# A change to a kernel

A Trainium2 kernel in raw Bass. Each change is traced through the code before it is run; then its result is given, and at the end why.

## The inputs

The reference program's inputs, by name, type and shape:

~~~text
x: float32 [12500, 64]
src: int32 [212500]
dst: int32 [212500]
edge_attr_64: float32 [212500, 64]
L0_gnn_W: float32 [64]
L1_gnn_W1_l: float32 [128, 64]
L1_gnn_b1: float32 [128]
L1_gnn_W1_r: float32 [128, 64]
L1_gnn_W2_l: float32 [64, 128]
L1_gnn_b2: float32 [64]
L1_gnn_W2_r: float32 [64, 128]
L2_gnn_W_fc: float32 [64, 64]
L2_gnn_W_fcr: float32 [64, 64]
L2_gnn_loop_W: float32 [64, 64]
L3_gnn_W: float32 [64, 64]
L3_gnn_b: float32 [64]
~~~

## The kernel

This version passes the check below. Parts that the changes do not touch are left out, as marked.

~~~python
import itertools
import numpy as np
import concourse.bass as bass
from concourse import mybir
from contextlib import ExitStack
P = 128
N, F, E, HID = 12500, 64, 212500, 128
T = -(-N // P)
SEGL = 228
NS = 9
TJ = T + NS
TK = T + NS + 1
CH = 8
GE = CH * P
G = -(-E // GE)
# ... lines 16 to 22 left out
BL = 6
SB = BL * P
STEPS = 140
HL = STEPS * SB
# ... lines 27 to 31 left out
XR = 4
# ... lines 33 to 36 left out
KL = KC // P
FIRST = 128
PAD = 16383
GPK = KC // GE
GP = G // GPK
C = G * CH
ROW = TK * P
# ... lines 44 to 50 stand in the diff
GCK = G // CKP
INFL = 4
FWD_T = 28
FWD_N = STEPS // FWD_T
BWD_N = STEPS // (T - FWD_T)
PARTS = tuple(itertools.pairwise((0, 25, 50, 74, T)))
TERMS = ((0, 0), (0, 1), (1, 0), (1, 1), (2, 0), (2, 1), (3, 0), (3, 1))
# ... lines 58 to 64 stand in the diff
assert G % (2 * SG) == 0 and T % UT == 0 and 0 < LEAD and HL >= G2 * GE and TK == NC * CK and TK * P < PAD + 1 and G % CKP == 0
assert E <= KC * P and G * GE <= KC * P and N < PAD and KC == 1 << LK and KC * P == 1 << NK and GP <= P
assert FWD_N * FWD_T == STEPS and BWD_N * (T - FWD_T) == STEPS and BWD_N == 2
def gnn_kernel(nc, x, first_row, first_dst, dst_blk, dst_cols, src_cols, src_keys, dst_keys, ea2, w0, w1, b1, w2, b2, wfcr, wfc,
               wfc_t, loop_w, w3b, out):
    fp32, bf16, fp16, i32, u32 = mybir.dt.float32, mybir.dt.bfloat16, mybir.dt.float16, mybir.dt.int32, mybir.dt.uint32
    i16, u8 = mybir.dt.int16, mybir.dt.uint8
# ... lines 72 to 76 left out
    with ctx:
        def sb(name, shape, dt=fp32):
            return ctx.enter_context(nc.sbuf_tensor(name, shape, dt))
        def sem(name):
            return ctx.enter_context(nc.semaphore(name))
# ... lines 82 to 87 left out
        pm_d = dram("pm_d", (STEPS, P, SB))
        gate_d = dram("gate_d", (2, HL + 64), bf16)
# ... lines 90 to 94 left out
        u = sb("u", [P, UB], u8)
# ... lines 96 to 108 left out
        ident = sb("ident", [P, P])
# ... lines 110 to 118 left out
        wbd = sb("wbd", [P, P])
# ... lines 120 to 129 left out
        carry = sb("carry", [P, 1])
# ... lines 131 to 133 left out
        aggs = batch[:, 0:2 * B7 * (F + 2)].rearrange("p (b t c) -> p b t c", b=2, t=B7)
        mean7, var7, sd7, rs7 = [sb(n, [P, B7]) for n in ("mean7", "var7", "sd7", "rs7")]
        def at(a, n, dt=fp32):
            return u[:, a:a + n].bitcast(dt)
        cat, hT, hidT = [at(a * B7 * P * 4, B7 * P * 4) for a in range(3)]
        cat = cat.rearrange("p (b j) -> p b j", j=P)
        raw0 = at(R0AT, U0 * CW, u8).rearrange("p (s e) -> p s e", s=U0)
# ... lines 141 to 152 stand in the diff
        OHAT = EXAT + XR * CH * F3 * 4
        ohf = [at(OHAT + a * CH * P * 4, CH * P * 4).rearrange("p (k e) -> p k e", k=CH) for a in range(2)]
        assert OHAT + 2 * CH * P * 4 <= UB
        wk = [at(a * KC * 4, KC * 4) for a in range(7)]
        keys = wk[0:2]
        posn = wk[2]
        src_k, dst_k = wk[3].bitcast(i32), wk[4].bitcast(i32)
        fa = [spare[0][:, a * 2304:a * 2304 + KC] for a in range(4)]
        eqs = spare[0][:, 0:KC + 1]
        segs, vrow = fa[1], fa[2]
        bits = spare[0][:, 4 * 2304:4 * 2304 + 896]
        fb = [spare[1][:, a * 2048:a * 2048 + KC] for a in range(4)]
        assert 4 * 2304 + 896 <= TJ * TW // 2
# ... lines 166 to 172 stand in the diff
        wide = ctx.enter_context(nc.psum_tensor("wide", [P, 4 * 512], fp32))
        fixed = wide[:, 1536:2048]
        flip = [ctx.enter_context(nc.psum_tensor(f"flip{i}", [P, 512], fp32))[:, :] for i in range(2)]
        four = [wide[:, a * 512:(a + 1) * 512] for a in range(4)]
        eh = [wide[:, h * 1024:h * 1024 + SB] for h in range(2)]
        s_sqr, s_term, s_sq = sem("s_sqr"), sem("s_term"), sem("s_sq")
        s_const, s_settled, s_in, s_prep, s_zero = sem("s_const"), sem("s_settled"), sem("s_in"), sem("s_prep"), sem("s_zero")
        s_cnt, s_wz = sem("s_cnt"), sem("s_wz")
        s_din, s_gate, s_carry, s_dcol = sem("s_din"), sem("s_gate"), sem("s_carry"), sem("s_dcol")
        k_in, k_step, k_tp, k_cp, k_e, l_tp, l_cp = [sem(n) for n in "k_in k_step k_tp k_cp k_e l_tp l_cp".split()]
        clr = [sem(f"clr{i}") for i in range(INFL)]
        cleared, clr_b = sem("cleared"), sem("clr_b")
        scat = [sem(f"scat{i}") for i in range(INFL)]
        scat_done = sem("scat_done")
        ld0 = [sem(f"ld0_{i}") for i in range(U0)]
        ld1 = [sem(f"ld1_{i}") for i in range(U1)]
        cv0 = [sem(f"cv0_{i}") for i in range(2)]
        cv1 = [sem(f"cv1_{i}") for i in range(2)]
        s_row = sem("s_row")
# ... lines 192 to 203 stand in the diff
        s_z, s_out = sem("s_z"), sem("s_out")
        landed = [sem(f"landed{i}") for i in range(SLOTS)]
        staged = [sem(f"staged{i}") for i in range(2)]
        exl = [sem(f"exl{i}") for i in range(XR)]
        s3 = {n: sem(f"{n}_3") for n in ("rows_ready slots_free oh_ready oh_free sums_ready sums_used step var root "
                                         "ex_free more_ready more_free").split()}
        NIN = 15
        NCONST = 17 + NK - LK
        NB = BL // 2
# ... lines 213 to 217 left out
        ACT_AT = {1: ((0, 4), (0, 6), (0, 8), (1, 4)), 2: ((0, 5), (0, 7), (0, 8)), 4: ((0, 4), (0, 8), (1, 4))}
        PE_AT = {1: (3, 5, 7), 2: (4, 6), 4: (3, 7)}
        def used(p):
            return used0 if p == 0 else used1
        def read(p):
            return read0 if p == 0 else read1
        def ring_of(p):
# ... lines 225 to 233 stand in the diff
                eng.wait_ge(used(p), q - nr + 1)
            copy(ring[:, q % nr, :], raw[:, q % nu, :]).then_inc(made[me], 1)
        def ends(p):
            return {0: (0, T * NC), 1: (0, 2 * T * NC), 2: (0, 2 * T * NC), 4: (2 * T * NC, 3 * T * NC)}[p]
        def ahead(p):
            return LA0 if p == 0 else LA1
        def conv_first(eng, copy, me, p):
            for q in range(ends(p)[0], ends(p)[0] + ahead(p)):
                conv(eng, copy, me, p, q)
        def conv_at(eng, copy, me, p, t, c):
            q = serial(p, t, c) + ahead(p)
            if q < ends(p)[1]:
                conv(eng, copy, me, p, q)
# ... lines 247 to 265 left out
        def _(dve):
            V = nc.vector
            steps = [0]
            def link(ins):
                steps[0] += 1
                ins.then_inc(s_prep, 1)
                dve.wait_ge(s_prep, steps[0])
                return steps[0]
# ... lines 274 to 276 left out
            link(V.tensor_tensor(bv, bv, ident[:, :].unsqueeze(1).to_broadcast([P, NK - LK, P]), ALU.mult))
# ... lines 278 to 280 left out
            link(V.tensor_tensor(sgm[:, 1:NK - LK], sg[:, 0:NK - LK - 1], sg[:, 1:NK - LK], ALU.mult))
# ... lines 282 to 299 left out
            def flip_signs(n, b):
                dve.wait_ge(k_step, ksteps[0])
                kstep(V.tensor_scalar(keys[1 - n % 2], keys[n % 2], sgm[:, b:b + 1], None, ALU.mult))
# ... lines 303 to 322 left out
            marks["last"] = link(V.tensor_scalar(last[0:1, 1:T + 1], flip[1][0:1, 0:T], 1.0, -1.0, ALU.max, ALU.add))
            dve.wait_ge(s_wz, 1)
            link(V.tensor_copy(wzu[:, F:2 * F], flip[0][0:F, 0:F]))
# ... lines 326 to 351 left out
            link(V.tensor_tensor(wk[3], eqs[:, 0:KC], posn, ALU.mult))
            link(V.tensor_tensor(wk[4], posn, wk[3], ALU.subtract))
# ... lines 354 to 356 left out
            link(V.tensor_scalar(wk[4], eqs[:, 1:KC + 1], -1.0, 1.0, ALU.mult, ALU.add))
            link(V.scalar_tensor_tensor(em, hi, float(PAD + FIRST), wk[4], ALU.is_lt, ALU.mult))
            link(V.scalar_tensor_tensor(count, posn, 1.0, start, ALU.add, ALU.subtract))
            link(V.tensor_tensor(Y, count, em, ALU.mult))
            link(V.tensor_scalar(hiC, hi, float(FIRST + T * P - 1), None, ALU.min))
            link(V.tensor_tensor(wk[4], vrow, lo, ALU.subtract))
            link(V.tensor_tensor(wk[5], wk[4], ov, ALU.mult))
            link(V.tensor_tensor(wk[4], wk[5], lo, ALU.add))
            link(V.tensor_tensor(wk[5], wk[4], posn, ALU.subtract))
            link(V.tensor_tensor(wk[4], wk[5], em, ALU.mult))
            link(V.tensor_tensor(keyA[:, 0::2], wk[4], posn, ALU.add))
            link(V.scalar_tensor_tensor(wk[4], hiC, basep[:, 0:1], em, ALU.subtract, ALU.mult))
            link(V.tensor_scalar(keyA[:, 1::2], wk[4], basep[:, 0:1], None, ALU.add))
            link(V.scalar_tensor_tensor(wk[4], vrow, float(FIRST), hiC, ALU.add, ALU.subtract))
            link(V.tensor_tensor(wk[5], wk[4], ov, ALU.mult))
            link(V.tensor_tensor(wk[4], wk[5], hiC, ALU.add))
            link(V.scalar_tensor_tensor(wk[5], wk[4], -float(FIRST), posn, ALU.add, ALU.subtract))
            link(V.tensor_tensor(wk[4], wk[5], em, ALU.mult))
            link(V.scalar_tensor_tensor(keyB[:, 1::2], wk[4], float(FIRST), posn, ALU.add, ALU.add))
            link(V.scalar_tensor_tensor(wk[4], lo, basep[:, 1:2], em, ALU.subtract, ALU.mult))
# ... lines 377 to 382 left out
            def cell(i):
# ... lines 384 to 391 left out
                link(V.scalar_tensor_tensor(sum_, il, float(TK), it, ALU.mult, ALU.add))
                link(V.scalar_tensor_tensor(row, ot, float(ROW), sum_, ALU.mult, ALU.add))
# ... lines 394 to 399 left out
            marks["gate"] = link(V.tensor_scalar(gate_b[:, :, 0:GSB + 1], gate_b[:, :, 0:GSB + 1], -1.0, BIG, ALU.add, ALU.mult))
            def per_node(col, a, b):
                return col[:, a:b].unsqueeze(2).to_broadcast([P, b - a, F])
            def centre(n):
                a, b = PARTS[n]
                link(V.tensor_reduce(has[:, a:b], xs[:, a:b, :], AX.X, ALU.add))
                marks["centre", n] = link(V.scalar_tensor_tensor(hk[:, a:b, :], per_node(has, a, b), -1.0 / F,
                                                                 xs[:, a:b, :], ALU.mult, ALU.add))
            def variance(n):
                a, b = PARTS[n]
                dve.wait_ge(s_sqr, n + 1)
                marks["var", n] = link(V.tensor_reduce(dinv[:, a:b], h0[:, a:b, :], AX.X, ALU.add))
            def scaled(n):
# ... lines 413 to 415 left out
                link(V.scalar_tensor_tensor(hk[:, a:b, :], hk[:, a:b, :], 0.0, per_node(dinv, a, b), ALU.max, ALU.mult))
                marks["h", n] = link(V.tensor_tensor(h0[:, a:b, :], hk[:, a:b, :],
                                                     w0s[:, :].unsqueeze(1).to_broadcast([P, b - a, F]), ALU.mult))
            def second(n):
                a, b = PARTS[n]
                dve.wait_ge(s_term, marks["term", n, 0])
                marks["rest", n] = link(V.tensor_tensor(h0[:, a:b, :], h0[:, a:b, :], tb0[:, a:b, 0:F], ALU.subtract))
            def third(n):
                a, b = PARTS[n]
                dve.wait_ge(s_term, marks["term", n, 1])
                marks["tab", 0] = link(V.tensor_tensor(tb0[:, a:b, 2 * F:F3], h0[:, a:b, :], tb0[:, a:b, F:2 * F], ALU.subtract))
# ... lines 427 to 457 left out
            def norm(xv, o):
                link(V.tensor_reduce(mean7[:, :], xv, AX.X, ALU.add))
                link(V.scalar_tensor_tensor(cen[:, :, :], each(mean7[:, :]), -1.0 / F, xv, ALU.mult, ALU.add))
                link(V.tensor_tensor(sq[:, :, :], cen[:, :, :], cen[:, :, :], ALU.mult))
# ... lines 462 to 465 left out
                link(V.scalar_tensor_tensor(o, cen[:, :, :], 0.0, each(rs7[:, :]), ALU.max, ALU.mult))
            def split(hv, to, m):
                link(V.tensor_copy(rows7(to, m), hv))
                link(V.tensor_tensor(cen[:, :, :], hv, rows7(to, m), ALU.subtract))
                link(V.tensor_copy(rows7(to, m, F, 2 * F), cen[:, :, :]))
                return link(V.tensor_tensor(rows7(to, m, 2 * F, F3), cen[:, :, :], rows7(to, m, F, 2 * F), ALU.subtract))
            def sums_out(p, t, counts=None):
                m, b = t // B7 % 2, t % B7
                dve.wait_ge(used(p), serial(p, t + 1))
                if counts is not None:
                    link(V.tensor_copy(counts, bank[t % 2][:, F3:WC]))
                V.tensor_reduce(aggs[:, m, b, 0:F], three(bank[t % 2][:, 0:F3]), AX.X, ALU.add).then_inc(read(p), 1)
                if b == B7 - 1:
# ... lines 479 to 515 stand in the diff
                for c in range(NC):
                    conv_at(dve, V.tensor_copy, 1, 0, t, c)
                    if c == 0 and t:
                        sums_out(0, t - 1, has[:, t - 1:t])
                        if t % B7 == 0:
                            tail0(t // B7 - 1)
                    if t < FWD_T:
                        if c % 2 == 0:
                            fwd(t * FWD_N + c // 2)
                    elif c == 1:
                        if st == 0:
                            dve.wait_ge(s_carry, 32)
# ... lines 528 to 542 left out
            link(V.tensor_scalar(nhas[:, :], has[:, :], -1.0, 1.0, ALU.mult, ALU.add))
            for h in range(2):
                dve.wait_ge(b_st[h], 32 * (STEPS // 2))
            def tail1(m):
                link(V.tensor_tensor(cat[:, :, 0:F], aggs[:, m % 2, :, 0:F], each(column(dinv, m * B7)), ALU.mult))
# ... lines 548 to 551 left out
            def rest1(m):
                dve.wait_ge(t_free[0], 6 * (m + 1))
                link(V.tensor_tensor(rows7(xs, m), rows7(xs, m), lin[:, :, F:2 * F], ALU.add))
                marks["tab", 2, m] = split(lin[:, :, 0:F], tab[0], m)
                marks["rest", 0, m] = marks["tab", 2, m]
            def layer(p, tail, rest):
                if p != 2:
                    conv_first(dve, V.tensor_copy, 1, p)
                for t in range(T):
                    m = t // B7 - 1
                    for c in range(NC):
# ... lines 563 to 573 left out
            def tail2(m):
                link(V.tensor_tensor(sq[:, :, :], aggs[:, m % 2, :, 0:F], each(column(dinv, m * B7)), ALU.mult))
# ... lines 576 to 578 left out
            def rest2(m):
                dve.wait_ge(t_free[1], 4 * (m + 1))
                link(V.tensor_tensor(cen[:, :, :], lin[:, :, F:2 * F], each(column(has, m * B7)), ALU.mult))
                link(V.tensor_tensor(sq[:, :, :], lin[:, :, 0:F], each(column(nhas, m * B7)), ALU.mult))
# ... lines 583 to 594 left out
            def product(g):
                dve.wait_ge(s3["rows_ready"], g + 1)
                V.tensor_tensor(exr[:, ds(g % XR, 1), :, 2 * F:F3].rearrange("p o k c -> p (o k) c"),
                                exr[:, ds(g % XR, 1), :, 0:F].rearrange("p o k c -> p (o k) c"),
                                ring3[:, ds(g % SLOTS, 1), :, :].rearrange("p o k c -> p (o k) c"),
                                ALU.mult).then_inc(s3["slots_free"], 1)
            def build_f(t, a):
                base = fixed[:, a % 4 * P:(a % 4 + 1) * P].unsqueeze(1).to_broadcast([P, CH // 2, P])
                def visit(g, v, first):
                    if not first:
                        product(g)
                    for half in range(2):
                        k = half * (CH // 2)
                        if first:
                            dve.wait_ge(s3["oh_free"], t * 2 + (half + 1))
                        else:
                            dve.wait_ge(s3["more_free"], g * 2 + (half - 1))
# ... lines 612 to 628 left out
            with dve.Fori(0, TURNS) as i:
                ga = hots(i, 0, load_last(dve, i * UT))
                for a in range(UT):
# ... lines 632 to 638 left out
                    if a7 == B7 - 1:
# ... lines 640 to 645 left out
                        chain(s3, base, 4, V.tensor_tensor(sq[:, :, :], cen[:, :, :], hrow[:, :, :], ALU.mult))
# ... lines 647 to 652 left out
                        chain(s3, base, 8, V.scalar_tensor_tensor(cen[:, :, :], each(mean7[:, :]), -1.0 / F, seven(xs, m),
                                                                  ALU.mult, ALU.add))
                        chain(s3, base, 9, V.tensor_tensor(sq[:, :, :], cen[:, :, :], cen[:, :, :], ALU.mult))
# ... lines 656 to 661 left out
                        chain(s3, base, 11, V.scalar_tensor_tensor(hrow[:, :, :], cen[:, :, :], 0.0, each(rs7[:, :]), ALU.max, ALU.mult))
                        settle(dve)
                        chain(s3, base, 12, V.tensor_copy(seven(tab[0], m), hrow[:, :, :]))
                        chain(s3, base, 13, V.tensor_tensor(cen[:, :, :], hrow[:, :, :], seven(tab[0], m), ALU.subtract))
                        settle(dve)
                        chain(s3, base, 14, V.tensor_copy(seven(tab[0], m, F, 2 * F), cen[:, :, :]))
                        chain(s3, base, 15, V.tensor_tensor(seven(tab[0], m, 2 * F, F3), cen[:, :, :],
                                                            seven(tab[0], m, F, 2 * F), ALU.subtract))
# ... lines 670 to 672 left out
            def rest4(m):
                dve.wait_ge(t_free[2], 3 * (m + 1))
                link(V.tensor_tensor(cen[:, :, :], lin[:, :, 0:F], each(rs7[:, :]), ALU.mult))
# ... lines 676 to 678 left out
        def _(pool):
            pool.memset(ident[:, :], 0.0).then_inc(s_const, 1)
# ... lines 681 to 684 left out
            pool.memset(wbd[:, :], 0.0).then_inc(s_const, 1)
# ... lines 686 to 692 left out
            pool.affine_select(out=ident[:, :], in_=ident[:, :], compare_op=ALU.not_equal, fill=1.0, base=0,
# ... lines 694 to 720 left out
            def scatter(i, g):
                if i == 0 and g % GCK == 0:
                    k = g // GCK
                    if k < CKP - 1:
                        pool.wait_ge(cleared, pool.value_load(ckt[0:1, k:k + 1], min_val=0, max_val=T - 1) + 1)
                        settle(pool)
                    else:
                        pool.wait_ge(cleared, T)
                if g >= INFL:
                    pool.wait_ge(scat[g % INFL], CH * 16 * (i * (G // INFL) + g // INFL))
                    pool.sem_inc(scat_done, 1)
                for k in range(CH):
                    c = g * CH + k
                    put(i, idx[i][:, c:c + 1], val[:, c:c + 1]).then_inc(scat[g % INFL], 16)
            def scattered(i):
                for g in range(G - INFL, G):
                    pool.wait_ge(scat[g % INFL], CH * 16 * (i * (G // INFL) + g // INFL + 1))
                    pool.sem_inc(scat_done, 1)
            pool.wait_ge(s_prep, marks["cell", 0])
            for g in range(G):
                if g == GREP:
                    repeated(0, tab[0], 0)
                scatter(0, g)
            scattered(0)
            repeated(1, tab[1], 0)
            pool.wait_ge(clr_b, 16 * T)
            for g in range(G // 2):
                scatter(1, g)
            repeated(2, tab[0], 0)
            for g in range(G // 2, G):
                scatter(1, g)
            scattered(1)
            pool.wait_ge(s_z, 16 * NBAT)
            for g in range(G):
                slot, st = g % SLOTS, g // SG % 2
                if g % SG == 0:
# ... lines 757 to 767 left out
        def _(sp):
            sp.dma_start(src_k, src_keys).then_inc(k_in, 16)
            sp.dma_start(dst_k, dst_keys).then_inc(k_in, 16)
            sp.dma_start(w0s[:, :], w0.partition_broadcast(P)).then_inc(s_in, 16)
# ... lines 772 to 774 left out
            sp.dma_start(b2s[:, :], b2.partition_broadcast(P)).then_inc(s_in, 16)
# ... lines 776 to 781 left out
            sp.dma_start(wbd[0:F, 0:F], wfcr).then_inc(s_in, 16)
            sp.dma_start(wbd[F:P, F:P], wfcr).then_inc(s_in, 16)
            def clear(i, tile):
                return sp.dma_start(grid[i][tile].rearrange("p (r e) -> p r e", e=CW),
                                    zt[:, :].unsqueeze(1).to_broadcast([P, NC, CW]))
            sp.wait_ge(s_zero, 1)
            for n in range(T):
                if n >= INFL:
                    sp.wait_ge(clr[n % INFL], 16 * (n // INFL))
                    sp.sem_inc(cleared, 1)
                clear(0, n).then_inc(clr[n % INFL], 16)
# ... lines 793 to 810 stand in the diff
            sp.wait_ge(scat_done, G)
            sp.dma_start(dcol_i, dst_cols).then_inc(s_dcol, 16)
            for p in (1, 2):
                for n in range(T):
                    for c in range(NC):
                        load(p, n, c)
            def load_stage(n):
                sp.dma_start(stage[:, n % 2, :], src_cols[:, n * SG * CH:(n + 1) * SG * CH]).then_inc(staged[n % 2], 16)
            def load_ex(g):
                half, k = (0, g) if g < G2 else (1, G - 1 - g)
                sp.dma_start(exr[:, g % XR, :, 0:2 * F],
                             ex_d[half, LEAD + k * GE:LEAD + (k + 1) * GE, :].rearrange("(k p) c -> p k c", p=P)
# ... lines 823 to 825 left out
            sp.wait_ge(used1, 2 * T * NC)
# ... lines 827 to 843 left out
            for n in range(T):
                for c in range(NC):
# ... lines 846 to 848 left out
        def _(act):
            S = nc.scalar
            act.dma_start(dst_b, dst_blk).then_inc(s_din, 16)
            act.wait_ge(s_const, NCONST)
            for i in range(2 * (NK - LK)):
                n = marks["turn", i][1]
                for k in range(4):
                    act.wait_ge(k_tp, i * 4 + k + 1)
                    S.activation(keys[1 - n % 2].rearrange("p (q c) -> p c q", c=KL)[:, 4 * k:4 * k + 4, :],
                                 four[k].rearrange("p (c q) -> p c q", c=4), ACT.Copy).then_inc(k_cp, 1)
            for j in range(12):
                act.wait_ge(l_tp, j + 1)
                col = colT[j // 4]
                S.activation(col.rearrange("p (n b) -> p b n", b=KL)[:, j % 4 * 4:j % 4 * 4 + 4, :],
                             wide[:, (j % 3) * 512:(j % 3) * 512 + 4 * GP].rearrange("p (b n) -> p b n", b=4),
                             ACT.Copy).then_inc(l_cp, 1)
            act.wait_ge(s_prep, marks["gate"])
            for h in range(2):
                act.dma_start(gate_d[h, 0:HL].rearrange("(b e) -> b e", e=GSB), gate_b[:, h, 0:GSB]).then_inc(s_gate, 16)
                act.dma_start(gate_d[h, HL:HL + 1].rearrange("(o e) -> o e", o=1),
                              gate_b[GB - 1:GB, h, GSB:GSB + 1]).then_inc(s_gate, 16)
            def squares(n):
                a, b = PARTS[n]
                act.wait_ge(s_prep, marks["centre", n])
                S.activation(h0[:, a:b, :], hk[:, a:b, :], ACT.Square).then_inc(s_sqr, 1)
            def roots(n):
                a, b = PARTS[n]
                act.wait_ge(s_prep, marks["var", n])
                S.activation(nhas[:, a:b], dinv[:, a:b], ACT.Sqrt, bias=epsc[:, :], scale=1.0 / F).then_inc(s_sq, 1)
            def term(n, c):
                a, b = PARTS[n]
                act.wait_ge(s_prep, marks["rest" if c else "h", n])
                S.activation(tb0[:, a:b, c * F:(c + 1) * F], h0[:, a:b, :], ACT.Copy).then_inc(s_term, 1)
# ... lines 882 to 888 left out
            squares(3)
            roots(2)
            term(0, 1)
            term(1, 0)
            roots(3)
            term(1, 1)
            term(2, 0)
# ... lines 896 to 912 stand in the diff
                    rooted[0] += 1
                    act.wait_ge(s_var, rooted[0])
                    S.activation(sd7[:, :], var7[:, :], ACT.Sqrt, bias=epsc[:, :], scale=1.0 / F).then_inc(s_root, 1)
                else:
                    act.wait_ge(s["var"], m + 1)
                    S.activation(sd7[:, :], var7[:, :], ACT.Sqrt, bias=epsc[:, :], scale=1.0 / F).then_inc(s["root"], 1)
            def copied(to, of):
                return S.activation(to, of, ACT.Copy)
            def keep_rows(table, m):
# ... lines 922 to 942 stand in the diff
                    act.wait_ge(b_st[h], 32 * (st // 2))
                for j in range(NB):
                    act.wait_ge(b_full, st * NB + j + 1)
                    S.activation(exo[h][:, :, 4 * j:4 * j + 4, :],
                                 flip[(st * NB + j) % 2].rearrange("p (m a c) -> p a m c", m=4, a=2),
                                 ACT.Copy).then_inc(b_free, 1)
                act.wait_ge(b_free, (st + 1) * NB)
# ... lines 950 to 960 stand in the diff
                for c in range(NC):
                    conv_at(act, copied, 0, 0, t, c)
                    if c == 0 and t and t % B7 == 0:
                        root()
                    if c == 0 and t % B7 == 1 and t > 1:
                        act.wait_ge(s_prep, marks["tab", 1, t // B7 - 1])
                        keep_rows(tab[1], t // B7 - 1)
                    if t < FWD_T:
                        if c % 2 == 0:
# ... lines 970 to 982 stand in the diff
                        maxima(st + 1)
                    if c == 4:
                        exps(st + 1)
                    if c == 5:
                        turned_out(st)
                    if c == 6 and st + 2 < STEPS:
                        maxima(st + 2)
# ... lines 990 to 994 left out
            for h in range(2):
                act.wait_ge(b_st[h], 32 * (STEPS // 2))
            def turned1(m):
                if m:
                    act.wait_ge(s_prep, marks["rest", 0, m - 1])
                for c, (a, n) in enumerate(FOUR):
                    act.wait_ge(t_full[0], m * 6 + c + 1)
                    S.activation(hT[:, a * P:(a + n) * P], flip[c][:, 0:n * P], ACT.Copy).then_inc(t_free[0], 1)
            def hidden1(m):
                for c, (a, n) in enumerate(FOUR):
                    act.wait_ge(t_full[0], m * 6 + c + 3)
                    S.activation(hidT[:, a * P:(a + n) * P], flip[c][:, 0:n * P], ACT.Relu,
                                 bias=b1s[:, :], scale=1.0).then_inc(t_free[0], 1)
            def outs1(m):
                for c, (a, n) in enumerate(FOUR):
                    act.wait_ge(t_full[0], m * 6 + c + 5)
                    S.activation(lin[:, a:a + n, :].rearrange("p b j -> p (b j)"), flip[c][:, 0:n * P],
                                 ACT.Copy).then_inc(t_free[0], 1)
# ... lines 1013 to 1015 left out
            def turned2(m):
                root()
                for c, (a, n) in enumerate(FOUR):
                    act.wait_ge(t_full[1], m * 4 + c + 1)
                    S.activation(hT[0:F, a * P:(a + n) * P], flip[c][0:F, 0:n * P], ACT.Copy).then_inc(t_free[1], 1)
            def outs2(m):
# ... lines 1022 to 1024 left out
                for c, (a, n) in enumerate(FOUR):
                    act.wait_ge(t_full[1], m * 4 + c + 3)
                    S.activation(lin[:, a:a + n, :].rearrange("p b j -> p (b j)"), flip[c][:, 0:n * P],
                                 ACT.Copy).then_inc(t_free[1], 1)
# ... lines 1029 to 1031 left out
            def turned4(m):
                for c, (a, n) in enumerate(FOUR):
                    act.wait_ge(t_full[2], m * 3 + c + 1)
                    S.activation(hT[0:F1, a * P:(a + n) * P], flip[c][0:F1, 0:n * P], ACT.Copy).then_inc(t_free[2], 1)
            def outs4(m):
# ... lines 1037 to 1039 left out
                S.activation(lin[:, :, 0:F], flip[0][:, 0:B7 * F].rearrange("p (b c) -> p b c", c=F),
                             ACT.Copy).then_inc(t_free[2], 1)
# ... lines 1042 to 1044 left out
            def layer(p, *parts):
                if p != 2:
                    conv_first(act, copied, 0, p)
                for t in range(T):
                    m = t // B7 - 1
                    for c in range(NC):
# ... lines 1051 to 1064 left out
        def _(pe):
            M = nc.tensor.matmul
            TP = nc.tensor.transpose
            pe.wait_ge(s_const, NCONST)
            pe.wait_ge(s_prep, marks["below"])
            for a in range(GPK):
                mm = M(flip[1][0:1, 0:T], ones[0:GP, 0:1], below[:, a, :], start=(a == 0), stop=(a == GPK - 1))
            mm.then_inc(s_cnt, 1)
            M(flip[0][0:F, 0:F], wts[:, :], lws[:, :], start=True, stop=True).then_inc(s_wz, 1)
            for i in range(2 * (NK - LK)):
                done, n = marks["turn", i]
                pe.wait_ge(k_step, done)
                for k in range(4):
                    for j in range(4):
                        mm = TP(four[k][:, j * P:(j + 1) * P], keys[n % 2][:, 4 * k + j::KL], ident[:, :])
                    mm.then_inc(k_tp, 1)
            done, n = marks["sorted"]
            K = keys[n % 2]
            pe.wait_ge(k_step, done)
            pe.wait_ge(s_prep, marks["code"])
            for j in range(12):
                if j >= 3:
                    pe.wait_ge(l_cp, j - 2)
                of = (fb[2], fb[3], keys[1 - n % 2])[j // 4]
                for b in range(4):
# ... lines 1090 to 1108 stand in the diff
                    w = st * NB + j
                    if w >= 2:
# ... lines 1111 to 1123 stand in the diff
                    if t == 0:
                        if j == T:
                            pe.wait_ge(s_ovf, 16 * NS * OVF[p])
                        elif p in (1, 2) and j < T and j % B7 == 0:
                            pe.wait_ge(s_prep, marks["tab", p, j // B7])
                    mm = M(bank[t % 2][:, 0:width], ring[:, q % nr, (j - c * CK) * P:(j - c * CK + 1) * P], table[:, j, 0:width],
                           start=j == 0, stop=j == TJ - 1)
                mm.then_inc(used(p), 1)
            pe.wait_ge(s_prep, marks["tab", 0])
            for t in range(T):
                st = (t - FWD_T) * 2
                for c in range(NC):
                    if t < FWD_T:
                        if c % 2 == 0:
                            fwd(t * FWD_N + c // 2)
# ... lines 1139 to 1147 left out
            def layer(p, width, table, *parts):
                for t in range(T):
                    m = t // B7 - 1
                    for c in range(NC):
# ... lines 1152 to 1156 left out
            def turns1(m):
# ... lines 1158 to 1160 left out
                for c, (b, n) in enumerate(FOUR):
                    for k in range(n):
                        mm = TP(flip[c][:, k * P:(k + 1) * P], cat[:, b + k, :], ident[:, :])
                    mm.then_inc(t_full[0], 1)
            def hidden1(m):
                for c, (b, n) in enumerate(FOUR):
                    pe.wait_ge(t_free[0], 6 * m + c + 1)
                    M(flip[c][:, 0:n * P], w1s[:, :], hT[:, b * P:(b + n) * P], start=True, stop=True).then_inc(t_full[0], 1)
            def outs1(m):
                for c, (b, n) in enumerate(FOUR):
                    pe.wait_ge(t_free[0], 6 * m + c + 3)
                    for k in range(n):
                        mm = M(flip[c][:, k * P:(k + 1) * P], hidT[:, (b + k) * P:(b + k + 1) * P], w2s[:, :], start=True, stop=True)
                    mm.then_inc(t_full[0], 1)
            layer(1, F3, tab[1], turns1, hidden1, outs1)
            def turns2(m):
# ... lines 1177 to 1179 left out
                for c, (b, n) in enumerate(FOUR):
                    for k in range(n):
                        mm = TP(flip[c][0:F, k * P:(k + 1) * P], hrow[:, b + k, :], ident[:, :])
                    mm.then_inc(t_full[1], 1)
            def outs2(m):
                for c, (b, n) in enumerate(FOUR):
                    pe.wait_ge(t_free[1], 4 * m + c + 1)
                    for k in range(n):
                        mm = M(flip[c][:, k * P:(k + 1) * P], hT[0:F, (b + k) * P:(b + k + 1) * P], wzu[:, :], start=True, stop=True)
                    mm.then_inc(t_full[1], 1)
            layer(2, F3, tab[0], turns2, outs2)
            def tile_sums(i, a, ga):
# ... lines 1192 to 1195 left out
                def visit(g, v, first):
                    pe.wait_ge(s3["slots_free"], g + 1)
                    for k in range(CH):
# ... lines 1199 to 1203 left out
                        mm = M(bank[a % 2][:, 0:F3], ohf[not first][:, k, :], exr[:, ds(g % XR, 1), k, :].rearrange("p o c -> p (o c)"),
                               start=first and k == 0, stop=False)
                        if k == 0 and not first:
                            mm.then_inc(s3["ex_free"], 1)
                        if k % (CH // 2) == CH // 2 - 1:
                            mm.then_inc(s3["oh_free" if first else "more_free"], 1)
                visits(pe, t, ga, gb, visit)
                M(bank[a % 2][:, 0:F3], zb[:, 0:P], zb[:, 0:F3], start=False, stop=True).then_inc(s3["sums_ready"], 1)
# ... lines 1212 to 1220 left out
            def turns4(m):
# ... lines 1222 to 1224 left out
                for c, (b, n) in enumerate(FOUR):
                    for k in range(n):
                        mm = TP(flip[c][0:F1, k * P:(k + 1) * P], aggs[:, m % 2, b + k, 0:F1], ident[:, :])
                    mm.then_inc(t_full[2], 1)
            def outs4(m):
                pe.wait_ge(t_free[2], 3 * m + 2)
                for k in range(B7):
                    mm = M(flip[0][:, k * F:(k + 1) * F], hT[0:F1, k * P:(k + 1) * P], w3s[:, :], start=True, stop=True)
                mm.then_inc(t_full[2], 1)
            pe.wait_ge(s3["step"], TURNS * (2 * N3 + 4))
            layer(4, WC, tab[0], turns4, outs4)
def kernel(**inputs):
# ... lines 1237 to 1250 left out
    ea = np.zeros((G * GE, F), f32)
    ea[:E] = a["edge_attr_64"]
    def cols(v):
# ... lines 1254 to 1259 left out
    ea2 = np.zeros((2, F, HL), f32)
    ea2[0, :, LEAD:] = ea[:G2 * GE].T
    ea2[1, :, LEAD:] = ea[:G2 * GE - 1:-1].T
    arrays = {
# ... lines 1264 to 1267 left out
        "dst_cols": cols(dst),
        "src_cols": cols(src),
        "src_keys": by_key["src"].reshape(P, KC),
        "dst_keys": by_key["dst"].reshape(P, KC),
        "ea2": ea2.reshape(P, HL),
# ... lines 1273 to 1292 left out
~~~

## The check

Each version is built for the chip and then run in the instruction-level simulator with its race detector on. The run must end, and the outputs must be finite and agree with the reference within bounds. A version can fail by a data race, a semaphore race, a deadlock, NaN or inf, wrong values, a read of memory that it has not written, or a refusal by the build. The simulator fills memory that was never written with NaN and refuses most reads of bytes that still belong to an earlier tile.

## Change 1, to the kernel above

~~~diff
--- before.py
+++ after.py
@@ -44,7 +44,7 @@
 CK = 12
 NC = TK // CK
 CW = CK * P
-U0, R0 = 8, 5
+U0, R0 = 6, 5
 U1, R1 = 10, 10
 LA0, LA1 = 3, 8
 CKP = 8
@@ -58,7 +58,8 @@
 LOWB = 3 * B7 * P * 4
 RING = LOWB
 FB = 0
-R0AT = 34048
+R0AT = 12 * SB * 4
+EARLY = 44
 UB = R0AT + (U0 + 2 * R0) * CW
 assert RING + (U1 + 2 * R1) * CW <= UB and 7 * KC * 4 <= UB
 assert U0 % 2 == 0 and U1 % 2 == 0 and (T * NC) % 2 == 0 and NS * SEGL >= KC > (NS - 1) * SEGL
@@ -141,12 +142,13 @@
         ring0 = at(R0AT + U0 * CW, R0 * CW * 2, bf16).rearrange("p (s e) -> p s e", s=R0)
         raw1 = at(RING, U1 * CW, u8).rearrange("p (s e) -> p s e", s=U1)
         ring1 = at(RING + U1 * CW, R1 * CW * 2, bf16).rearrange("p (s e) -> p s e", s=R1)
-        ea = [at(FB + h * SB * 4, SB * 4) for h in range(2)]
-        pm = [at(FB + (2 + h) * SB * 4, SB * 4) for h in range(2)]
-        gate = [at(FB + 4 * SB * 4 + h * SB * 2, SB * 2, bf16) for h in range(2)]
-        mx, xe = at(FB + 5 * SB * 4, SB * 4), at(FB + 6 * SB * 4, SB * 4)
-        exo = [at(FB + (7 + 2 * h) * SB * 4, 2 * SB * 4).rearrange("p (h m c) -> p h m c", h=2, m=2 * BL) for h in range(2)]
-        assert FB + 11 * SB * 4 <= R0AT
+        unit = SB * 4
+        area = [at(FB + a * unit, unit) for a in range(12)]
+        half = [at(FB + a * (unit // 2), unit // 2, bf16) for a in range(24)]
+        f_ea, f_pm, f_gate = [area[a] for a in (0, 1, 6, 7)], area[2:4], half[16:20]
+        b_ea, b_pm, b_gate = area[0:2], area[2:5], half[10:12]
+        mx, xe = area[6], area[7]
+        exo = [at(FB + (8 + 2 * h) * unit, 2 * unit).rearrange("p (h m c) -> p h m c", h=2, m=2 * BL) for h in range(2)]
         ring3 = at(0, SLOTS * CH * F * 4).rearrange("p (s k c) -> p s k c", s=SLOTS, k=CH)
         EXAT = SLOTS * CH * F * 4
         exr = at(EXAT, XR * CH * F3 * 4).rearrange("p (s k c) -> p s k c", s=XR, k=CH)
@@ -166,7 +168,7 @@
         colT = [w[:, 0:C] for w in wk[3:6]]
         dst_b = batch.bitcast(i32)[0:GB, 0:2 * (GSB + 2)].rearrange("p (h e) -> p h e", h=2)
         gate_b = wk[6].bitcast(bf16)[0:GB, 0:2 * (GSB + 2)].rearrange("p (h e) -> p h e", h=2)
-        h0 = at(R0AT, T * F * 4).rearrange("p (t c) -> p t c", c=F)
+        h0 = at(UB - T * F * 4, T * F * 4).rearrange("p (t c) -> p t c", c=F)
         tb0 = tab[0][:, 0:T, :]
         pair = ctx.enter_context(nc.psum_tensor("pair", [P, 2 * 512], fp32))
         bank = [pair[:, 0:512], pair[:, 512:1024]]
@@ -192,12 +194,15 @@
         used0, used1 = sem("used0"), sem("used1")
         read0, read1 = sem("read0"), sem("read1")
         s_ovf, s_var, s_root = sem("s_ovf"), sem("s_var"), sem("s_root")
-        f_ld = [sem(f"f_ld{h}") for h in range(2)]
+        f_le = [sem(f"f_le{h}") for h in range(4)]
+        f_lg = [sem(f"f_lg{h}") for h in range(4)]
         f_mm, f_scan = sem("f_mm"), sem("f_scan")
         f_st = [sem(f"f_st{h}") for h in range(2)]
-        b_ld = [sem(f"b_ld{h}") for h in range(2)]
-        b_pm, b_mm, b_scan, b_carry, b_sub, b_ex, b_xe, b_full, b_free = [
-            sem(n) for n in "b_pm b_mm b_scan b_carry b_sub b_ex b_xe b_full b_free".split()]
+        b_le = [sem(f"b_le{h}") for h in range(2)]
+        b_lg = [sem(f"b_lg{h}") for h in range(2)]
+        b_lp = [sem(f"b_lp{h}") for h in range(3)]
+        b_max, b_mm, b_scan, b_carry, b_sub, b_ex, b_xe, b_full, b_free = [
+            sem(n) for n in "b_max b_mm b_scan b_carry b_sub b_ex b_xe b_full b_free".split()]
         b_st = [sem(f"b_st{h}") for h in range(2)]
         t_full = [sem(f"t_full{p}") for p in range(3)]
         t_free = [sem(f"t_free{p}") for p in range(3)]
@@ -225,9 +230,13 @@
             return (ld0, cv0, raw0, ring0, U0, R0) if p == 0 else (ld1, cv1, raw1, ring1, U1, R1)
         def serial(p, t, c=0):
             return (ORD[p] * T + t) * NC + c
+        def owner(p, q):
+            return (0 if q % 3 == 0 else 1) if p == 0 else q % 2
+        def nth(p, q):
+            return (q // 3 + 1 if q % 3 == 0 else q - q // 3) if p == 0 else q // 2 + 1
         def conv(eng, copy, me, p, q):
             ready, made, raw, ring, nu, nr = ring_of(p)
-            if q % 2 != me:
+            if owner(p, q) != me:
                 return
             eng.wait_ge(ready[q % nu], 16 * (q // nu + 1))
             if q >= nr:
@@ -479,37 +488,37 @@
                     dve.wait_ge(read(p), ORD[p] * T + t + 1)
             def fwd(st):
                 h = st % 2
-                dve.wait_ge(f_ld[h], 48 * (st // 2 + 1))
+                dve.wait_ge(f_lg[st % 4], 32 * (st // 4 + 1))
                 if st >= 2:
                     dve.wait_ge(f_st[h], 16 * (st // 2))
                 dve.wait_ge(f_mm, st + 1)
                 if st:
                     dve.wait_ge(f_scan, st)
-                V.tensor_tensor_scan(pm[h], gate[h], eh[h], pm[1 - h][:, SB - 1:SB], ALU.add, ALU.max).then_inc(f_scan, 1)
+                V.tensor_tensor_scan(f_pm[h], f_gate[st % 4], eh[h], f_pm[1 - h][:, SB - 1:SB], ALU.add, ALU.max).then_inc(f_scan, 1)
             def bwd_scan(st):
                 h = st % 2
-                dve.wait_ge(b_ld[h], 64 * (st // 2 + 1))
+                dve.wait_ge(b_lg[h], 32 * (st // 2 + 1))
                 if st:
                     dve.wait_ge(b_carry, st)
                     dve.wait_ge(b_sub, st)
-                dve.wait_ge(b_pm, st + 1)
-                V.tensor_tensor_scan(mx[:, ::-1], gate[h][:, ::-1], eh[h][:, ::-1], carry[:, :], ALU.add, ALU.max).then_inc(b_scan, 1)
+                dve.wait_ge(b_max, st + 1)
+                V.tensor_tensor_scan(mx[:, ::-1], b_gate[h][:, ::-1], eh[h][:, ::-1], carry[:, :], ALU.add, ALU.max).then_inc(b_scan, 1)
                 dve.wait_ge(b_scan, st + 1)
                 V.tensor_copy(carry[:, :], mx[:, 0:1]).then_inc(b_carry, 1)
             def bwd_sub(st):
                 dve.wait_ge(b_mm, st + 1)
-                V.tensor_tensor(pm[st % 2], eh[st % 2], mx, ALU.subtract).then_inc(b_sub, 1)
+                V.tensor_tensor(b_pm[st % 3], eh[st % 2], mx, ALU.subtract).then_inc(b_sub, 1)
             def bwd_mul(st):
                 dve.wait_ge(b_ex, st + 1)
                 if st:
                     dve.wait_ge(b_full, st * NB)
-                V.tensor_tensor(xe, eh[st % 2], pm[st % 2], ALU.mult).then_inc(b_xe, 1)
+                V.tensor_tensor(xe, eh[st % 2], b_pm[st % 3], ALU.mult).then_inc(b_xe, 1)
             def tail0(m):
                 link(V.tensor_tensor(rows7(xs, m), rows7(xs, m), aggs[:, m % 2, :, 0:F], ALU.add))
                 norm(rows7(xs, m), hrow[:, :, :])
                 marks["tab", 1, m] = split(hrow[:, :, :], tab[1], m)
             dve.wait_ge(s_gate, 64)
-            link(V.memset(pm[1], 0.0))
+            link(V.memset(f_pm[1], 0.0))
             conv_first(dve, V.tensor_copy, 1, 0)
             for t in range(T):
                 st = (t - FWD_T) * 2
@@ -793,18 +802,64 @@
             for n in range(T - INFL, T):
                 sp.wait_ge(clr[n % INFL], 16 * (n // INFL + 1))
                 sp.sem_inc(cleared, 1)
+            for n in range(EARLY):
+                if n >= INFL:
+                    sp.wait_ge(clr_b, 16 * (n - INFL + 1))
+                clear(1, n).then_inc(clr_b, 16)
             def load(p, n, c):
                 ready, made, raw, ring, nu, nr = ring_of(p)
                 q = serial(p, n, c)
                 if q >= nu:
-                    sp.wait_ge(made[q % 2], (q - nu) // 2 + 1)
+                    sp.wait_ge(made[owner(p, q - nu)], nth(p, q - nu))
                 sp.dma_start(raw[:, q % nu, :], grid[1 if p == 4 else 0][n][:, c * CW:(c + 1) * CW]).then_inc(ready[q % nu], 16)
+            def fwd_edges(st):
+                if st >= 4:
+                    sp.wait_ge(f_mm, st - 3)
+                sp.dma_start(f_ea[st % 4], ea2[:, st * SB:(st + 1) * SB]).then_inc(f_le[st % 4], 16)
+            def bwd_edges(st):
+                h, b = st % 2, STEPS - 1 - st
+                if st >= 2:
+                    sp.wait_ge(b_mm, st - 1)
+                sp.dma_start(b_ea[h], ea2[:, b * SB:(b + 1) * SB]).then_inc(b_le[h], 16)
+                for a in range(2):
+                    sp.dma_start(b_gate[h][a * F:(a + 1) * F, :],
+                                 gate_d[a, b * SB + 1:(b + 1) * SB + 1].partition_broadcast(F)).then_inc(b_lg[h], 16)
+            def bwd_maxima(st):
+                b = STEPS - 1 - st
+                if st >= 3:
+                    sp.wait_ge(b_full, (st - 2) * NB)
+                sp.dma_start(b_pm[st % 3], pm_d[b:b + 1, :, :].rearrange("o p e -> (o p) e")).then_inc(b_lp[st % 3], 16)
             sp.wait_ge(s_prep, marks["tab", 0])
+            for st in range(4):
+                fwd_edges(st)
             for n in range(T):
                 sp.wait_ge(scat_done, load_last(sp, n + 1) + 1)
+                st = (n - 1 - FWD_T) * 2
                 for c in range(NC):
                     load(0, n, c)
-                clear(1, n).then_inc(clr_b, 16)
+                    if 1 <= n <= FWD_T and c % 2 == 0:
+                        k = (n - 1) * FWD_N + c // 2 + 4
+                        if k < STEPS:
+                            fwd_edges(k)
+                    if n == FWD_T and c == NC - 1:
+                        sp.wait_ge(s_carry, 32)
+                        for h in range(2):
+                            sp.wait_ge(f_st[h], 16 * (STEPS // 2))
+                        for k in range(2):
+                            bwd_maxima(k)
+                            bwd_edges(k)
+                        bwd_maxima(2)
+                    if n > FWD_T:
+                        if c == 2 and st + 2 < STEPS:
+                            bwd_edges(st + 2)
+                        if c == 4 and st + 3 < STEPS:
+                            bwd_edges(st + 3)
+                        if c == 6 and st + 3 < STEPS:
+                            bwd_maxima(st + 3)
+                        if c == 8 and st + 4 < STEPS:
+                            bwd_maxima(st + 4)
+                if EARLY + n < T:
+                    clear(1, EARLY + n).then_inc(clr_b, 16)
             for h in range(2):
                 sp.wait_ge(b_st[h], 32 * (STEPS // 2))
             sp.wait_ge(used0, T * NC)
@@ -896,17 +951,10 @@
             term(2, 1)
             term(3, 0)
             term(3, 1)
-            def load_gate(sm, h, e0):
-                act.dma_start(gate[h][0:F, :], gate_d[0, e0:e0 + SB].partition_broadcast(F)).then_inc(sm, 16)
-                act.dma_start(gate[h][F:P, :], gate_d[1, e0:e0 + SB].partition_broadcast(F)).then_inc(sm, 16)
-            def load_f(st):
-                act.dma_start(ea[st % 2], ea2[:, st * SB:(st + 1) * SB]).then_inc(f_ld[st % 2], 16)
-                load_gate(f_ld[st % 2], st % 2, st * SB)
-            def load_b(st):
-                h, b = st % 2, STEPS - 1 - st
-                act.dma_start(ea[h], ea2[:, b * SB:(b + 1) * SB]).then_inc(b_ld[h], 16)
-                act.dma_start(pm[h], pm_d[b:b + 1, :, :].rearrange("o p e -> (o p) e")).then_inc(b_ld[h], 16)
-                load_gate(b_ld[h], h, b * SB + 1)
+            def fwd_gate(st):
+                for a in range(2):
+                    act.dma_start(f_gate[st % 4][a * F:(a + 1) * F, :],
+                                  gate_d[a, st * SB:(st + 1) * SB].partition_broadcast(F)).then_inc(f_lg[st % 4], 16)
             rooted = [0]
             def root(s=None, m=None):
                 if s is None:
@@ -922,21 +970,18 @@
                 act.dma_start(trow[m * B7 * P:(m + 1) * B7 * P, :].rearrange("(t p) c -> p t c", p=P),
                               table[:, m * B7:(m + 1) * B7, :]).then_inc(s_row, 16)
             def maxima(st):
-                act.wait_ge(b_ld[st % 2], 64 * (st // 2 + 1))
+                act.wait_ge(b_lp[st % 3], 16 * (st // 3 + 1))
                 if st >= 2:
                     act.wait_ge(b_xe, st - 1)
-                S.activation(eh[st % 2], pm[st % 2], ACT.Copy).then_inc(b_pm, 1)
+                S.activation(eh[st % 2], b_pm[st % 3], ACT.Copy).then_inc(b_max, 1)
             def fwd(st):
-                if st:
-                    act.wait_ge(f_scan, st)
-                if st + 1 < STEPS:
-                    load_f(st + 1)
                 act.wait_ge(f_scan, st + 1)
-                act.dma_start(pm_d[st:st + 1, :, :].rearrange("o p e -> (o p) e"), pm[st % 2]).then_inc(f_st[st % 2], 16)
+                act.dma_start(pm_d[st:st + 1, :, :].rearrange("o p e -> (o p) e"), f_pm[st % 2]).then_inc(f_st[st % 2], 16)
+                if st + 4 < STEPS:
+                    fwd_gate(st + 4)
             def exps(st):
-                h = st % 2
                 act.wait_ge(b_sub, st + 1)
-                S.activation(pm[h], pm[h], ACT.Exp).then_inc(b_ex, 1)
+                S.activation(b_pm[st % 3], b_pm[st % 3], ACT.Exp).then_inc(b_ex, 1)
             def turned_out(st):
                 h, b = st % 2, STEPS - 1 - st
                 if st >= 2:
@@ -950,11 +995,10 @@
                 for a in range(2):
                     act.dma_start(ex_d[a, b * SB:(b + 1) * SB, :].rearrange("(p k) c -> p (k c)", k=BL),
                                   exo[h][:, a, :, :].rearrange("p m c -> p (m c)")).then_inc(b_st[h], 16)
-                if st + 2 < STEPS:
-                    load_b(st + 2)
             act.wait_ge(s_prep, marks["tab", 0])
             act.dma_start(trow.rearrange("(t p) c -> p t c", p=P), tab[0][:, 0:T, :]).then_inc(s_row, 16)
-            load_f(0)
+            for st in range(4):
+                fwd_gate(st)
             conv_first(act, copied, 0, 0)
             for t in range(T):
                 st = (t - FWD_T) * 2
@@ -970,13 +1014,8 @@
                             fwd(t * FWD_N + c // 2)
                         continue
                     if st == 0 and c == 0:
-                        act.dma_start(carry[0:F, :], pm[1][F:P, SB - 1:SB]).then_inc(s_carry, 16)
-                        act.dma_start(carry[F:P, :], pm[1][0:F, SB - 1:SB]).then_inc(s_carry, 16)
-                        act.wait_ge(s_carry, 32)
-                        for h in range(2):
-                            act.wait_ge(f_st[h], 16 * (STEPS // 2))
-                        load_b(0)
-                        load_b(1)
+                        act.dma_start(carry[0:F, :], f_pm[1][F:P, SB - 1:SB]).then_inc(s_carry, 16)
+                        act.dma_start(carry[F:P, :], f_pm[1][0:F, SB - 1:SB]).then_inc(s_carry, 16)
                         maxima(0)
                     if c == 2:
                         exps(st)
@@ -1090,19 +1129,19 @@
                     a = (j % 4 * 4 + b) * P
                     mm = TP(wide[:, (j % 3) * 512 + b * GP:(j % 3) * 512 + (b + 1) * GP], of[0:GP, a:a + P], ident[0:GP, 0:GP])
                 mm.then_inc(l_tp, 1)
-            def features(h):
+            def features(h, edges):
                 for a, b in ((0, 512), (512, SB)):
-                    mm = M(eh[h][:, a:b], wbd[:, :], ea[h][:, a:b], start=True, stop=True)
+                    mm = M(eh[h][:, a:b], wbd[:, :], edges[:, a:b], start=True, stop=True)
                 return mm
             def fwd(st):
-                pe.wait_ge(f_ld[st % 2], 48 * (st // 2 + 1))
+                pe.wait_ge(f_le[st % 4], 16 * (st // 4 + 1))
                 if st >= 2:
                     pe.wait_ge(f_scan, st - 1)
-                features(st % 2).then_inc(f_mm, 1)
+                features(st % 2, f_ea[st % 4]).then_inc(f_mm, 1)
             def bwd_features(st):
-                pe.wait_ge(b_ld[st % 2], 64 * (st // 2 + 1))
+                pe.wait_ge(b_le[st % 2], 16 * (st // 2 + 1))
                 pe.wait_ge(b_scan, st + 1)
-                features(st % 2).then_inc(b_mm, 1)
+                features(st % 2, b_ea[st % 2]).then_inc(b_mm, 1)
             def bwd_turns(st):
                 pe.wait_ge(b_xe, st + 1)
                 for j in range(NB):
@@ -1111,13 +1150,13 @@
                         pe.wait_ge(b_free, w - 1)
                     for n in range(2):
                         cols = slice(2 * j + n, SB, BL)
-                        TP(flip[w % 2][:, n * 2 * P:n * 2 * P + P], pm[st % 2][:, cols], ident[:, :])
+                        TP(flip[w % 2][:, n * 2 * P:n * 2 * P + P], b_pm[st % 3][:, cols], ident[:, :])
                         mm = TP(flip[w % 2][:, n * 2 * P + P:(n + 1) * 2 * P], xe[:, cols], ident[:, :])
                     mm.then_inc(b_full, 1)
             def chunk(p, t, c, width, table):
                 ready, made, raw, ring, nu, nr = ring_of(p)
                 q = serial(p, t, c)
-                pe.wait_ge(made[q % 2], q // 2 + 1)
+                pe.wait_ge(made[owner(p, q)], nth(p, q))
                 if c == 0 and ORD[p] * T + t >= 2:
                     pe.wait_ge(read(p), ORD[p] * T + t - 1)
                 for j in range(c * CK, min((c + 1) * CK, TJ)):
~~~

### Trace

1. The diff in order.
   - `U0` goes from 8 to 6. `R0AT` becomes `12 * SB * 4`, and `EARLY = 44` is new.
   - The overlay on `u` is renamed into `area`, `half`, `f_*` and `b_*`. `h0` moves to `UB - T*F*4`.
   - `f_ld` and `b_ld` are split into `f_le[4]`, `f_lg[4]`, `b_le[2]`, `b_lg[2]` and `b_lp[3]`. The old semaphore `b_pm` becomes `b_max`.
   - `owner` and `nth` share pass 0 conversions one third to two thirds.
   - The DVE functions `fwd`, `bwd_scan`, `bwd_sub` and `bwd_mul` use the new names.
   - SP gains 44 early clears of `grid[1]`, and it takes over the edge, backward-gate and maxima loads.
   - ACT loses those loads and keeps `fwd_gate`.
   - PE takes the new operands and waits.

2. Space. `SB*4` is 3072, so `R0AT` = 36864 and `UB` = 36864 + 16*1536 = 61440. The earlier `UB` was 34048 + 18*1536 = 61696, so `u` shrinks. `RING` = 10752, and 10752 + 30*1536 = 56832 fits. With KC = 2048, 7*8192 = 57344 fits. The third-phase bound is 32768 + SLOTS*2048, and SLOTS ≤ 14 satisfies both the old and the new `UB`.

3. `h0` now covers 36352..61440. Does any part meet `gate_b`, which a DMA still reads? `gate_b` starts at 49152. If it has 128 rows, it is 840 columns and 3368 bytes and ends at 52520. Old part 2 of `h0` was 46848..52992, and new part 2 is 49152..55296. On that assumption `gate_b` lies in part 2 both times, so whichever wait guards it (lines 882 to 888 are left out) would guard the same part. The overlap with `area[11]`, 33792..36864, touches only `exo[1]`, written long after `marks["tab", 0]`.

4. Overlay, forward phase: `f_ea` is areas 0, 1, 6, 7; `f_pm` is 2, 3; `f_gate` is half 16..19, which is areas 8, 9. Backward phase: `b_ea` is 0, 1; `b_pm` is 2, 3, 4; `b_gate` is half 10, 11, which is area 5; `mx` is 6; `xe` is 7; `exo` is 8..11. Each phase is disjoint. At the change of phase SP waits `s_carry` 32 and both `f_st` at 16*70 before `bwd_maxima(0)`. The last stores follow scan 139, and each scan follows its `f_mm`, so all readers of 0..3 and 6..9 are done.

5. `owner` and `nth`: q = 0, 3, 6 go to ACT with counts 1, 2, 3. q = 1, 2, 4, 5 go to DVE with counts 1, 2, 3, 4, since 5 - 1 = 4. For q = 881, 881 % 3 = 2 and the count is 881 - 293 = 588 = 2*294. `load` waits on the owner of q-6, the last reader of that raw slot. For p ≥ 1 the expressions equal the old parity ones. This holds.

6. Forward slots. `fwd_edges(k)` waits `f_mm` ≥ k-3, which is PE's matmul k-4 on the same slot. `f_le[k%4]` therefore has one DMA outstanding. `fwd_gate(st+4)` comes after `act.wait_ge(f_scan, st + 1)`, which frees gate slot st%4. Its two DMAs add 32, and the scan waits for the complete 32.

7. Does SP, now in one queue of waits, block a load somebody needs? `load(0,n,c)` has q = 9n+c and needs conversion q-6, made at step 9(n-1)+c. The edge issued there is k = (n-1)*5 + c//2 + 4 and waits for PE's step (n-1)*5 + c//2, which is the same step. Its edges went out four steps earlier, and its chunks are loaded already. At n = 28, c = 8 SP waits for the carry, which ACT issues at step 252. The conversion there is q = 255, while loads up to 260 are out. No cycle appears.

8. Backward, n = 29 gives st = 0: edges 2 and 3, maxima 3 and 4. n = 97 gives st = 136: edges 138 and 139, maxima 139. `bwd_edges(st)` waits `b_mm` ≥ st-1. `bwd_features` itself waits `b_scan`, so the old gate is consumed too. `bwd_maxima` waits `b_full` ≥ (st-2)*NB, after the transposes reading that `b_pm` slot. The latest blocking point needs PE within step (n-1, 8). The engines there need loads to 9n+2, and at c = 4 loads to 9n+4 are out. PE's placing of `bwd_features` is left out, but any column of that tile is covered.

9. Early clears on SP:
   `sp.wait_ge(clr_b, 16 * (n - INFL + 1))`
   `clear(1, n).then_inc(clr_b, 16)`
   For n = 0..3 four clears go out without a wait, all adding to the one semaphore `clr_b`. At n = 4 the wait is for 16, with four DMAs in flight adding up to 64. Which of them supplies the 16? On completion order, the Trainium skill's page on DMA says it is not FIFO per issuing engine, and that two DMAs in flight sharing one semaphore can fill an intermediate count between them.

10. Does a line make the increments distinct or ordered? Clears 0 to 3 have no wait between them. At n = 20 the wait is 272 (17 clears) while up to 20 have been issued, so any three unfinished clears can be the missing ones. At n = 43 it is 640 of up to 688. By contrast, the grid 0 loop uses `clr[n % INFL]`, one semaphore per slot, and relays through `cleared`. There each semaphore has one DMA outstanding when waited on.

11. Is the data harmed? The 44 clears write distinct tiles, and the wait only throttles. The data consumer is `pool.wait_ge(clr_b, 16 * T)`, which is the total: 44 + 54 = 98 clears. So values stay right and no data race follows. The wait itself, however, can be met by different increments, and this happens on every schedule at n = 4.

12. Remaining semaphores. `s_carry` is waited at its total 32. `b_lg` and `b_lp` are refilled only after a full wait. The later clears of `EARLY + n` have no intermediate wait. Only `clr_b` has the fault.

13. Weighing. The layout, slots and SP order close. The single certain fault is the partial wait on `clr_b` with four clears in flight, reached early in SP's program and before the edge loads. The forecast is a semaphore race. The remaining doubt is whether the detector treats same-queue DMAs as ordered; the per-slot semaphores elsewhere point the other way.

Verdict before the run: it fails with a semaphore race (chance of passing: 12 in 100).

### Result

The version failed with a semaphore race.

~~~text
SemaphoreRace: SP (I-29450) waits for semaphore $126 clr_b >= 16, which can be met by SP (I-29445) (incremented it to 16) and also by SP (I-29448) (incremented it to 64): on hardware the wait may pass after either.
~~~

## Why change 1 failed

Another version passed the same check. Against the failing version:

~~~diff
--- before.py
+++ after.py
@@ -183,7 +183,8 @@
         s_din, s_gate, s_carry, s_dcol = sem("s_din"), sem("s_gate"), sem("s_carry"), sem("s_dcol")
         k_in, k_step, k_tp, k_cp, k_e, l_tp, l_cp = [sem(n) for n in "k_in k_step k_tp k_cp k_e l_tp l_cp".split()]
         clr = [sem(f"clr{i}") for i in range(INFL)]
-        cleared, clr_b = sem("cleared"), sem("clr_b")
+        clr_b = [sem(f"clr_b{i}") for i in range(INFL)]
+        cleared = sem("cleared")
         scat = [sem(f"scat{i}") for i in range(INFL)]
         scat_done = sem("scat_done")
         ld0 = [sem(f"ld0_{i}") for i in range(U0)]
@@ -752,7 +753,8 @@
                 scatter(0, g)
             scattered(0)
             repeated(1, tab[1], 0)
-            pool.wait_ge(clr_b, 16 * T)
+            for n in range(INFL):
+                pool.wait_ge(clr_b[n], 16 * len(range(n, T, INFL)))
             for g in range(G // 2):
                 scatter(1, g)
             repeated(2, tab[0], 0)
@@ -804,8 +806,8 @@
                 sp.sem_inc(cleared, 1)
             for n in range(EARLY):
                 if n >= INFL:
-                    sp.wait_ge(clr_b, 16 * (n - INFL + 1))
-                clear(1, n).then_inc(clr_b, 16)
+                    sp.wait_ge(clr_b[n % INFL], 16 * (n // INFL))
+                clear(1, n).then_inc(clr_b[n % INFL], 16)
             def load(p, n, c):
                 ready, made, raw, ring, nu, nr = ring_of(p)
                 q = serial(p, n, c)
@@ -859,7 +861,7 @@
                         if c == 8 and st + 4 < STEPS:
                             bwd_maxima(st + 4)
                 if EARLY + n < T:
-                    clear(1, EARLY + n).then_inc(clr_b, 16)
+                    clear(1, EARLY + n).then_inc(clr_b[(EARLY + n) % INFL], 16)
             for h in range(2):
                 sp.wait_ge(b_st[h], 32 * (STEPS // 2))
             sp.wait_ge(used0, T * NC)
~~~

The early clear loop throttles on one shared semaphore. For n = 0 to 3, `clear(1, n).then_inc(clr_b, 16)` runs with no wait, so four DMAs that can add up to 64 are open when n = 4 executes `sp.wait_ge(clr_b, 16 * (n - INFL + 1))`, a wait for 16. The message says that wait can be met by I-29445, which brought the count to 16, or by I-29448, which brought it to 64. Those are likely the first and fourth clears. The deciding rule is in the message, and the Trainium skill's DMA page agrees: completion is not FIFO per issuing engine, and DMAs in flight on one semaphore fill each other's counts.

In the kernel before the change, `clear(1, n).then_inc(clr_b, 16)` also shared `clr_b`, but the printed wait was Pool's total, `16 * T`, which needs every clear.

The repair makes `clr_b` a list. `sp.wait_ge(clr_b[n % INFL], 16 * (n // INFL))` then meets one outstanding clear, n - 4. The later clears keep the same slots, and Pool waits for 25, 25, 24 and 24 clears, 98 in all. This cures the ambiguity.

By the code a chip's data would be safe: the clears write distinct tiles, the early wait only throttles, and Pool already waited for 1568. No chip run shows this (not run).

On a chip. Only the checker objects to this; by the code and the pages no harm to the result on a chip follows (not run).

The trace in hindsight. The forecast was right. Steps 9 and 10 decided it: four clears open at n = 4, a wait for 16, a possible 64, exactly the values in the message. Recounted: 272 of up to 320 at n = 20, 640 of up to 688 at n = 43, 44 + 54 = 98 clears. Step 3 assumed 128 rows for `gate_b` and left its guarding wait to unprinted lines; step 8 rested on the unprinted place of `bwd_features`. The result settles step 13's doubt: the detector does not take the completions of clears on one queue as ordered. The other version passes with the layout and SP order of steps 2 to 8 unaltered.

To carry over. When a change adds a partial wait on a semaphore that until then was awaited only at its total, look at the DMAs open on it at that wait: if the increment of one that the wait does not count is ordered neither after the wait nor after the increments that the wait counts, the wait does not say which has finished.
